# A change to a kernel

A Trainium2 kernel in raw Bass. Each change is traced through the code before it is run; then its result is given, and at the end why.

## The inputs

From the reference program:

~~~python
kernel_name = 'mk_xattn_ffn_d1_seqx_r4_a3f61a'
~~~

The reference program's inputs, by name, type and shape:

~~~text
x: float32 [2, 1024, 256]
ctx_1024: float32 [2, 64, 256]
L0_xattn_Wq: float32 [256, 16, 64]
L0_xattn_Wk: float32 [256, 16, 64]
L0_xattn_Wv: float32 [256, 16, 64]
L0_xattn_Wth1: float32 [16, 16]
L0_xattn_Wth2: float32 [16, 16]
L0_xattn_Wo: float32 [16, 64, 256]
L0_ffn_centroids: float32 [8, 256]
L0_ffn_ln_g: float32 [256]
L0_ffn_ln_b: float32 [256]
L0_ffn_w1: float32 [8, 256, 1024]
L0_ffn_b1: float32 [8, 1024]
L0_ffn_w2: float32 [8, 1024, 256]
L0_ffn_b2: float32 [8, 256]
~~~

## The kernel

This version passes the check below. Parts that the changes do not touch are left out, as marked.

~~~python
import concourse.bass as bass
from concourse import mybir
from contextlib import ExitStack
P = 128
B, Q, C = 2, 1024, 256
K, H, D = 64, 16, 64
T = B * Q // P
CC = C // P
HD = H * D
K8 = 8
KG = K // K8
GROUPS = B * KG
COLS = H * K
E, F = 8, 1024
FC = F // P
CAP = B * Q // E
# ... lines 17 to 25 left out
LO = 16
EPS = 1e-5
WARM = 12
TAKEN = -3.0e38
# ... lines 30 to 36 stand in the diff
    rows_dram = nc.dram_tensor("rows_scratch", (B * Q, 2 * C), f32, kind="Internal").ap()
    with ExitStack() as top:
        def sb(name, shape, dt=f32, ctx=top):
# ... lines 40 to 46 stand in the diff
        exp_r = sb("exp_r", [LO, P], f32r)
        tri_b = sb("tri_b", [P, P], bf16)
        ones_b = sb("ones_b", [P, 4 * P], bf16)
        cent = sb("cent", [P, CC, E])
        gbs = sb("gbs", [P, 2, CC])
        b1s = sb("b1s", [P, E * FC])
        b2s = sb("b2s", [P, E, C])
        mhalf = sb("mhalf", [P, T])
        ident = cst[:, C_ID:C_ID + P]
        iota = cst[:, C_IOTA:C_IOTA + LO]
        tok = cst[:, C_TOK:C_TOK + T]
        smask = cst[:, C_SM:C_SM + LO]
# ... lines 59 to 64 stand in the diff
        G = sb("G", [P, GB, ST, 2 * C])
        yF = sb("yF", [P, CC, CAP])
        yT = sb("yT", [P, 2, 2, CC, CAP], f32r)
        hT = sb("hT", [P, 2, FC, CAP])
        sb("rest_of_factors", [P, 2 * B * CC * COLS + 2 * GROUPS * C - 2 * GB * ST * C - 5 * CC * CAP - 2 * FC * CAP])
# ... lines 70 to 77 stand in the diff
        bst2 = sb("bst2", [P, 2, 6])
        mv2 = sb("mv2", [P, 2, 2])
        sc = sb("sc", [P, 2, 8])
        S = sb("S", [P, E, T])
        M = sb("M", [P, NT, T])
# ... lines 83 to 91 left out
        Hoh = sb("Hoh", [P, T, LO])
        Htk = sb("Htk", [P, T, LO], f32r)
# ... lines 94 to 110 stand in the diff
        w1s = sb("w1s", [P, 2, CC, F])
        w2s = sb("w2s", [P, 2, FC, C])
        with ExitStack() as tiles:
            pr = sb("pr", [P, 2, COLS], f32, tiles)
            pT = sb("pT", [P, 2, 2, COLS], f32r, tiles)
            x1 = sb("x1", [P, 2, C], f32, tiles)
# ... lines 117 to 128 stand in the diff
        s_pv, s_x1, s_bn2, s_mv2 = sem("attn_made"), sem("x1_made"), sem("x1_stats"), sem("x1_mean_var")
        s_ln, s_yn, s_res = sem("ln_steps"), sem("yn_made"), sem("residual_made")
        s_row = [sem("row_stored_even"), sem("row_stored_odd")]
        s_yT, s_yTs, s_scp, s_sc = sem("yn_transposed"), sem("ynT_copied"), sem("scores_in_psum"), sem("scores_made")
        r_m, r_tr, r_cnt, r_tot = sem("masked_scores"), sem("scores_spread"), sem("counted"), sem("totals_made")
        r_j, r_int, r_neg, r_bits, r_cand = (sem("r_" + n) for n in ("sum", "sum_int", "neg", "bits", "cand"))
        r_ge, r_inc, r_rank, r_sel = sem("r_ge"), sem("r_inc"), sem("r_rank"), sem("r_sel")
        r_slt, r_slot, r_hl, r_pen1, r_pen, r_mpre = (sem("r_" + n) for n in ("slt", "slot", "hl", "pen1", "pen", "mpre"))
        r_loh, r_hoh, r_htk, r_init = sem("r_loh"), sem("r_hoh"), sem("r_htk"), sem("r_init")
        r_R, r_Rt, r_Rx, r_Rxm = sem("r_R"), sem("r_Rt"), sem("r_Rx"), sem("r_Rxm")
        r_idx = sem("r_idx")
        e_w1 = [sem("w1_even"), sem("w1_odd")]
        e_w1h, e_w1l = sem("w1_high"), sem("w1_rest")
        e_w2 = [sem("w2_even"), sem("w2_odd")]
        e_g = [sem(f"gathered{i}") for i in range(GB * ST)]
# ... lines 144 to 147 left out
        def wait(eng, s, val):
            if isinstance(val, int) and val <= 0:
                return
            eng.wait_ge(s, val)
        def wait_alone(eng, s, val):
            wait(eng, s, val)
            if not isinstance(val, int):
                eng.nop(nofuse=True)
        def steps(eng, first, loop_from, loop_to, last, step):
            for i in range(first, loop_from):
                step(i, i % 2)
            with eng.Fori(loop_from, loop_to - 1, 2) as i:
                step(i, loop_from % 2)
                step(i + 1, 1 - loop_from % 2)
            for i in range(loop_to, last):
                step(i, i % 2)
        def live(t, n=T):
            return not isinstance(t, int) or 0 <= t < n
        def searches(k):
# ... lines 167 to 184 stand in the diff
                wait(eng, s_evD, (f + 1) // 2)
            else:
                wait(eng, s_evD, MIXED // 2 + f - MIXED + 1)
        def copy_fill(f, copy):
# ... lines 189 to 209 stand in the diff
        @block.sync
        def _(sp):
# ... lines 212 to 239 stand in the diff
                sp.dma_start(w1s[:, v], w1[e].rearrange("(c p) f -> p c f", p=P)).then_inc(e_w1[v], 16)
                sp.wait_ge(e_o, ST * (e - 1))
# ... lines 242 to 258 stand in the diff
                    wait(pool, s_exp, t + 1)
                    wait_alone(pool, s_rc, t + 1)
                    p4 = pr[:, v, :].rearrange("p (g i k) -> p g i k", g=KG, i=H)
                    pool_mul = nc.gpsimd.tensor_tensor(
                        p4, p4, rs[:, v, :].unsqueeze(1).unsqueeze(3).to_broadcast([P, KG, H, K8]), ALU.mult)
                    pool_mul.then_inc(s_pn, 1)
# ... lines 265 to 295 stand in the diff
                    pool.wait_ge(r_R, e)
                nc.gpsimd.tensor_tensor(Htk[:], Hoh[:], tok.unsqueeze(2).to_broadcast([P, T, LO]), ALU.mult).then_inc(r_htk, 1)
# ... lines 298 to 307 left out
            def w1_rest(e, v, part):
                if part == 0:
                    pool.wait_ge(e_w1h, e + 1)
                c, half = part // 2, slice(part % 2 * F // 2, (part % 2 + 1) * F // 2)
# ... lines 312 to 318 left out
            def bias(e):
# ... lines 320 to 330 left out
            for k in range(SLOTS):
# ... lines 332 to 339 left out
                if 0 <= e < E:
# ... lines 341 to 343 left out
                    bias(e)
                    y_rest(e, v)
            for i in range(GB * ST):
# ... lines 347 to 381 stand in the diff
                    wait(act, s_pv, t - 1)
# ... lines 383 to 414 stand in the diff
                if e >= 2:
                    act.wait_ge(e_h, FC // 2 * (e - 1))
                nc.scalar.activation(w1p[:, 0, v], w1s[:, v], ACT.Copy).then_inc(e_w1h, 1)
            def rows(e, v):
                act.wait_ge(e_gT, e + 1)
                if e > 0:
                    act.wait_ge(e_yl, CC * e)
                if e >= 2:
                    act.wait_ge(e_h, FC // 2 * (e - 1))
                for c in range(CC):
                    for to in (yF[:, c, :], yT[:, 0, v, c, :]):
                        nc.scalar.activation(to, bank[0][:, c * CAP:(c + 1) * CAP], ACT.Identity,
                                             scale=gbs[:, 0, c:c + 1], bias=gbs[:, 1, c:c + 1]).then_inc(e_yT, 1)
            def hidden(e, v, g):
# ... lines 429 to 431 left out
                for h in range(2):
                    f = 2 * g + h
# ... lines 434 to 439 stand in the diff
            nc.scalar.activation(exp_r[:], expand, ACT.Copy).then_inc(r_init, 1)
            for k in range(SLOTS):
# ... lines 442 to 445 left out
                if 0 <= u < E:
                    act.wait_ge(r_R, u + 1)
                    nc.scalar.activation(Rt[:], bank[3][0:LO, 0:LO], ACT.Copy).then_inc(r_Rt, 1)
# ... lines 449 to 456 left out
        def _(dve):
            nc.vector.memset(ones_b[:], 1.0).then_inc(s_ones, 1)
# ... lines 459 to 476 stand in the diff
                        nc.vector.tensor_tensor(mix[:, o], wrep[:, o, :].unsqueeze(2).to_broadcast([P, H, K8]),
                                                cst[:, C_I8:C_I8 + K8].unsqueeze(1).to_broadcast([P, H, K8]),
# ... lines 479 to 515 stand in the diff
                    wait(dve, s_x1, t + 1)
                    nc.vector.bn_stats(bst2[:, v, :], x1[:, v, :]).then_inc(s_bn2, 1)
                t = s - 1
                if live(t):
                    v = par(t, u, 1)
                    wait(dve, s_exp, t + 1)
                    nc.vector.tensor_reduce(sm[:, v, :], pr[:, v, :].rearrange("p (g i k) -> p i g k", g=KG, i=H),
                                            AX.XY, ALU.add).then_inc(s_sum, 1)
                t = s - 2
                if live(t):
# ... lines 526 to 528 left out
                    nc.vector.tensor_tensor(pT[:, 1, v, q], bank[4][:], pT[:, 0, v, q].bitcast(f32),
                                            ALU.subtract).then_inc(s_pTs, 1)
# ... lines 531 to 535 left out
                    nc.vector.reciprocal(rs[:, v, :], sm[:, v, :]).then_inc(s_rc, 1)
                t = s - 3
# ... lines 538 to 544 stand in the diff
                    v = par(t, u, 2)
                    q = slice(512, 1024)
                    wait(dve, s_pTh, 2 * t + 2)
                    nc.vector.tensor_tensor(pT[:, 1, v, q], bank[5][:], pT[:, 0, v, q].bitcast(f32),
                                            ALU.subtract).then_inc(s_pTs, 1)
# ... lines 550 to 572 stand in the diff
            nc.vector.memset(bank[3][:, V_PEN:V_PEN + T], 0.0).then_inc(r_init, 1)
            ones_v, pen, Mpre = bank[3][:, V_ONE:V_ONE + 2 * T], bank[3][:, V_PEN:V_PEN + T], bank[3][:, V_MPRE:V_MPRE + T]
            slt_v, slot = bank[3][:, V_SLT:V_SLT + T], bank[3][:, V_SLOT:V_SLOT + T].bitcast(i32)
            shl = [bank[3][:, V_SHL + h * T:V_SHL + (h + 1) * T].bitcast(i32) for h in range(2)]
# ... lines 577 to 695 left out
        def _(pe):
            def mm(out_, l, r, start, stop):
                return nc.tensor.matmul(out_, l, r, start=start, stop=stop)
            def mm3(out_, l, r, start, stop):
                mm(out_, l(0), r(0), start, False)
                mm(out_, l(0), r(1), False, False)
                return mm(out_, l(1), r(0), False, stop)
            pe.wait_ge(s_ones, 1)
            for _ in range(WARM):
                mm(bank[7][:], ones_b[:, 0:P], ones_b[:], True, True)
            pe.wait_ge(s_in["ctx"], 16)
            f = 0
            for w, name in ((wk_s, "wk"), (wv_s, "wv")):
                pe.wait_ge(s_in[name], 16)
                for g in range(2):
                    for j in range(4):
                        for c in range(CC):
                            last = mm(bank[f][:, j * P:(j + 1) * P], w[:, c, (4 * g + j) * P:(4 * g + j + 1) * P],
# ... lines 714 to 729 stand in the diff
            for side in range(2):
                for g in range(8):
                    wait_copied(pe, max(f - 8, 11 + 8 * side))
                    for h in range(2):
                        for c in range(CC):
                            last = nc.tensor.transpose(bank[f % 8][:, h * C + c * P:h * C + (c + 1) * P],
                                                       AB[:, side, c, 2 * g + h, :, :].rearrange("p h k -> p (h k)"), ident)
                    last.then_inc(s_fill, 1)
# ... lines 738 to 745 stand in the diff
                        k, c = g // 4 * KG + g % 2 * 4 + j, g % 4 // 2
                        last = mm(fill_bank(f)[:, j * P:(j + 1) * P], ABT[:, 0, k, c * P:(c + 1) * P], mix_s, True, True)
                else:
                    for j in range(2):
                        last = mm(fill_bank(f)[:, j * C:(j + 1) * C], mix_s, ABT[:, 1, 2 * g + j, :], True, True)
# ... lines 751 to 773 stand in the diff
                        for j in range(4):
                            q = (4 * g + j) * P
                            last = nc.tensor.transpose(bank[4 + g][:, j * P:(j + 1) * P], pr[:, v, q:q + P], ident)
                        last.then_inc(s_pT, 1)
# ... lines 778 to 815 stand in the diff
                    wait(pe, s_x1, t)
                    for g in range(KG):
                        wait(pe, s_pTs, 2 * t + g // 4 + 1)
                        last = mm3(bank[6][:, 0:C], lambda i: pT[:, i, v, g * P:(g + 1) * P],
# ... lines 820 to 825 stand in the diff
            def spread_scores(k):
                pe.wait_ge(r_m, k + 1)
                for j in range(T2):
                    col = M[:].rearrange("p n (s j) -> p j (n s)", j=T2)[:, j, :]
                    last = nc.tensor.transpose(search_bank(k)[:, j * P:(j + 1) * P], col, ident)
                last.then_inc(r_tr, 1)
            def total(k, r):
                pe.wait_ge(r_cnt, ROUNDS * k + r + 1)
                mm(search_bank(k)[:, A_TOT:A_TOT + NT], cntb[:].to_broadcast([P, P]), oh_b[:], True, True).then_inc(r_tot, 1)
            def ranks(k):
# ... lines 836 to 839 left out
                mm(rank, ones_b[:, 0:P], INC[:], False, True).then_inc(r_rank, 1)
            def tokens(k):
                pe.wait_ge(r_htk, k + 1)
                pe.wait_ge(r_loh, k + 1)
                for t in range(T):
                    last = mm(bank[3][0:LO, 0:LO], Loh[:, t, :], Htk[:, t, :], t == 0, t == T - 1)
# ... lines 846 to 849 left out
            def rows(e):
# ... lines 851 to 853 left out
                for a in range(ST):
                    pe.wait_ge(e_g[ST * b + a], 16 * (e // GB + 1))
                    for c in range(CC):
                        last = nc.tensor.transpose(bank[0][:, c * CAP + a * P:c * CAP + (a + 1) * P],
# ... lines 858 to 899 left out
            for k in range(SLOTS):
# ... lines 901 to 915 left out
                if searches(k):
                    ranks(k)
# ... lines 918 to 924 stand in the diff
    from concourse import mybir as mb
    from concourse.bass_utils import run_bass_kernel_spmd as run
    a = {k: np.asarray(v) for k, v in inputs.items()}
    g, b = a["L0_ffn_ln_g"], a["L0_ffn_ln_b"]
    consts = np.zeros((P, C_END), np.float32)
# ... lines 930 to 949 left out
    for r in range(DIRECT + 1, ROUNDS + 1, 2):
        ic[:, r] ^= BASE_BITS
# ... lines 952 to 957 stand in the diff
        "wv": a["L0_xattn_Wv"].reshape(C, HD),
        "wo": a["L0_xattn_Wo"].reshape(HD, C),
        "wth1": a["L0_xattn_Wth1"],
        "wth2T": a["L0_xattn_Wth2"].T,
# ... lines 962 to 978 left out
~~~

## The check

Each version is built for the chip and then run in the instruction-level simulator with its race detector on. The run must end, and the outputs must be finite and agree with the reference within bounds. A version can fail by a data race, a semaphore race, a deadlock, NaN or inf, wrong values, a read of memory that it has not written, or a refusal by the build. The simulator fills memory that was never written with NaN and refuses most reads of bytes that still belong to an earlier tile. The race detector takes semaphore waits and drains, with what follows from them, as order. Queue order serves between TensorE's matmuls and transposes, except in the row-tile case below; on another engine it does not order a compute instruction's write after an earlier compute instruction's read, whatever the distance. It also counts as data races, when nothing orders them, two engines on one PSUM bank and 32-partition quadrant, reads included; two matmuls from different row tiles of one tiling mode into one bank and quadrant; and two Pool instructions in which different Q7 cores both read or both write the same 16 partitions, the cores being counted from each operand's start partition. A wait on an engine's compute instruction covers its earlier compute instructions. Most reads of SBUF or PSUM bytes last written under another tensor's name are refused, padding included.

## Change 1, to the kernel above

~~~diff
--- before.py
+++ after.py
@@ -30,7 +30,7 @@
 C_ID, C_TRI, C_I8, C_IOTA, C_TOK, C_SM, C_EX, C_W, C_OH, C_END = 0, 128, 256, 264, 280, 296, 312, 440, 568, 584
 V_ONE, V_PEN, V_MPRE, V_SLT, V_SLOT, V_SHL = 64, 96, 112, 128, 144, 160
 A_TOT, A_RANK, A_CAND, A_BITS, A_NEG, A_SHI = 256, 288, 336, 338, 340, 342
-def build(nc, x, ctxT, wqT, wk, wv, wo, wth1, wth2T, centT, gb, w1, b1, w2, b2, consts, iconsts, out):
+def build(nc, x, xT, ctxT, wqT, wk, wv, wo, wth1, wth2T, centT, gb, w1, b1, w2, b2, consts, iconsts, out):
     f32, f32r, bf16, i32 = mybir.dt.float32, mybir.dt.float32r, mybir.dt.bfloat16, mybir.dt.int32
     ALU, ACT, AX = mybir.AluOpType, mybir.ActivationFunctionType, mybir.AxisListType
     ds = bass.ds
@@ -40,7 +40,8 @@
             return ctx.enter_context(nc.sbuf_tensor(name, shape, dt))
         def sem(name):
             return top.enter_context(nc.semaphore(name))
-        bank = [top.enter_context(nc.psum_tensor(f"bank{i}", [P, 512], f32)) for i in range(8)]
+        pair = [top.enter_context(nc.psum_tensor(f"pair{i}", [P, 1024], f32)) for i in range(4)]
+        bank = [pair[i // 2][:, i % 2 * 512:(i % 2 + 1) * 512] for i in range(8)]
         cst = sb("cst", [P, C_END])
         ics = sb("ics", [P, ROUNDS + 1], i32)
         oh_b = sb("oh_b", [P, NT], bf16)
@@ -59,6 +60,12 @@
         expand = cst[0:LO, C_EX:C_EX + P]
         step_w = cst[:, C_W:C_W + ROUNDS * NT].rearrange("p (r j) -> p r j", r=ROUNDS)
         xs = sb("xs", [P, T, C])
+        xTs = sb("xTs", [P, CC, B * Q])
+        wneg = sb("wneg", [P, HD // P])
+        inv_c = sb("inv_c", [P, P])
+        gcent = sb("gcent", [P, CC, E])
+        gcen0 = sb("gcen0", [P, CC, E])
+        bcent = sb("bcent", [P, E])
         with ExitStack() as attention:
             Am = sb("Am", [P, 2, B, CC, COLS], f32r, attention)
             Bm = sb("Bm", [P, 2, GROUPS, C], f32r, attention)
@@ -70,8 +77,6 @@
         bst = sb("bst", [P, T, 6])
         mv1 = sb("mv1", [P, T, 2])
         r1 = sb("r1", [P, T])
-        nmr = sb("nmr", [P, T])
-        mxh = sb("mxh", [P, 2, 2, H])
         mx = sb("mx", [P, 2, H])
         sm = sb("sm", [P, 2, H])
         rs = sb("rs", [P, 2, H])
@@ -94,17 +99,16 @@
         Rt = sb("Rt", [LO, LO], f32r)
         Rx = sb("Rx", [P, LO])
         idx = sb("idx", [P, E, ST], i32)
-        xn = sb("xn", [P, 2, C])
-        xnT = sb("xnT", [P, 2, 2, C], f32r)
+        xTp = sb("xTp", [P, 2, 2, C], f32r)
         with ExitStack() as prep:
             wrep = sb("wrep", [P, 2, H], f32, prep)
             mix = sb("mix", [P, 2, H, K8], f32, prep)
-            ctx_s = sb("ctx_s", [P, CC, B * K], f32, prep)
-            wqT_s = sb("wqT_s", [P, HD // P, C], f32, prep)
-            wo_s = sb("wo_s", [P, HD // P, C], f32, prep)
-            kvT = sb("kvT", [P, 2, HD // P, 2, B * K], f32, prep)
             AB = sb("AB", [P, 2, CC, GROUPS, H, K8], f32, prep)
             with ExitStack() as early:
+                ctx_s = sb("ctx_s", [P, CC, B * K], f32, early)
+                wqT_s = sb("wqT_s", [P, HD // P, C], f32, early)
+                wo_s = sb("wo_s", [P, HD // P, C], f32, early)
+                kvT = sb("kvT", [P, 2, HD // P, B * K], f32, early)
                 wk_s = sb("wk_s", [P, CC, HD], f32, early)
                 wv_s = sb("wv_s", [P, CC, HD], f32, early)
             ABT = sb("ABT", [P, 2, GROUPS, C], f32, prep)
@@ -117,12 +121,13 @@
             row = sb("row", [P, 2, 2 * C], f32, tiles)
             yTs = sb("yTs", [P, 2, C], f32, tiles)
         w1p = sb("w1p", [P, 2, 2, CC, F], f32r)
-        s_in = {n: sem("in_" + n) for n in ("cst", "ctx", "wk", "wv", "wq", "wo", "rep", "small", "x")}
-        s_consts, s_ones, s_zero, s_mix = sem("consts_made"), sem("ones_made"), sem("zeros_made"), sem("mix_made")
+        s_in = {n: sem("in_" + n) for n in ("cst", "ctx", "wk", "wv", "wq0", "wq1", "wo", "rep", "small", "x", "xT", "b2")}
+        s_consts, s_ones, s_mix = sem("consts_made"), sem("ones_made"), sem("mix_made")
         s_fill, s_evA, s_evD = sem("bank_filled"), sem("filled_copied_act"), sem("filled_copied_dve")
         s_bn1, s_mv1, s_ve1, s_r1 = sem("x_stats"), sem("x_mean_var"), sem("x_var_eps"), sem("x_rstd")
-        s_nmr, s_xn, s_xT = sem("x_minus_mean_rstd"), sem("xn_made"), sem("xn_transposed")
-        s_xTh, s_xTs = sem("xnT_high"), sem("xnT_rest")
+        s_wm, s_wcA, s_wcD = sem("wq_mean"), sem("wq_centred_act"), sem("wq_centred_dve")
+        s_xTh, s_xTs = sem("xT_high"), sem("xT_rest")
+        s_gc, s_gm, s_cent = sem("gain_centroids"), sem("their_means"), sem("centred_centroids")
         s_lg, s_mx, s_sub, s_exp = sem("logits_made"), sem("max_made"), sem("max_subtracted"), sem("exp_made")
         s_sum, s_rc, s_pn = sem("sum_made"), sem("recip_made"), sem("probs_made")
         s_pT, s_pTh, s_pTs = sem("probs_transposed"), sem("probsT_high"), sem("probsT_rest")
@@ -167,18 +172,25 @@
             return 0 <= k < E - 1
         def par(t, u, lag):
             return (u - lag) % 2
-        A_FIRST, A_LOOP, A_LOOP_END, A_LAST = -2, 7, 13, T + 7
+        A_FIRST, A_LOOP, A_LOOP_END, A_LAST = -1, 5, 15, T + 4
         SLOTS = E + 3
         W1_PARTS = 4
         def search_bank(k):
             return bank[6 + k % 2]
         def state(k, col):
             return bank[7 - k % 2][:, col:col + 1].bitcast(i32)
-        MIXED, LATE, FILLS = 36, 46, 52
+        MIXED, LATE, FILLS = 36, 44, 52
+        MIXED_BANK = (4, 5, 6, 7, 2, 3, 4, 5, 6, 7, 4, 5, 4, 5, 6, 7)
         def late(s):
-            return {0: range(LATE, LATE + 3), 1: range(LATE + 3, FILLS)}.get(s, ()) if isinstance(s, int) else ()
+            return {0: range(LATE, LATE + 4), 1: range(LATE + 4, FILLS)}.get(s, ()) if isinstance(s, int) else ()
         def fill_bank(f):
-            return bank[f % 8 if f < LATE else 4 + (f - LATE) % 3]
+            return bank[f % 8 if f < MIXED else MIXED_BANK[f - MIXED]]
+        def bank_before(f):
+            b = MIXED_BANK[f - MIXED]
+            return max(n for n in range(f) if (n % 8 if n < MIXED else MIXED_BANK[n - MIXED]) == b)
+        def mixed_side(f):
+            n = f - MIXED
+            return n // 4 % 2, n // 8 * 4 + n % 4
         def wait_copied(eng, f):
             if f < MIXED:
                 wait(eng, s_evA, f // 2 + 1)
@@ -189,21 +201,19 @@
             src = bank[f % 8]
             if f < 4:
                 side, g = f // 2, f % 2
-                for o in range(2):
-                    q = slice(o * D, (o + 1) * D)
-                    last = copy(kvT[q, side, 4 * g:4 * g + 4, o, :], src[q].rearrange("p (j n) -> p j n", j=4),
-                                1.0 if side else D ** -0.5)
+                last = copy(kvT[:, side, 4 * g:4 * g + 4, :], src.rearrange("p (j n) -> p j n", j=4),
+                            1.0 if side else D ** -0.5)
             elif f < 20:
                 side, g = (f - 4) // 8, (f - 4) % 8
-                cc, h = g // 4, g % 4 * 4
-                last = copy(AB[:, side, cc, :, h:h + 4, :].rearrange("p g h k -> p h g k"),
+                cc, h = g // 4, g % 4 // 2 * 8 + g % 2
+                last = copy(AB[:, side, cc, :, h:h + 7:2, :].rearrange("p g h k -> p h g k"),
                             src[:].rearrange("p (h g k) -> p h g k", h=4, g=GROUPS), 1.0)
             else:
                 side, g = (f - 20) // 8, (f - 20) % 8
                 last = copy(ABT[:, side, 2 * g:2 * g + 2, :], src[:].rearrange("p (g c) -> p g c", g=2), 1.0)
             return last
         def mixed(f, part):
-            side, g = (f - MIXED) // 8, (f - MIXED) % 8
+            side, g = mixed_side(f)
             if side == 0:
                 return Am[:, part, g // 4, g % 4 // 2, (g % 2) * 512:(g % 2 + 1) * 512]
             return Bm[:, part, 2 * g:2 * g + 2, :].rearrange("p g c -> p (g c)")
@@ -212,28 +222,31 @@
             sp.dma_start(ctx_s[:], ctxT.rearrange("(c p) n -> p c n", p=P)).then_inc(s_in["ctx"], 16)
             sp.dma_start(wk_s[:], wk.rearrange("(c p) n -> p c n", p=P)).then_inc(s_in["wk"], 16)
             sp.dma_start(wv_s[:], wv.rearrange("(c p) n -> p c n", p=P)).then_inc(s_in["wv"], 16)
-            sp.dma_start(wqT_s[:], wqT.rearrange("(j p) n -> p j n", p=P)).then_inc(s_in["wq"], 16)
+            for h in range(2):
+                sp.dma_start(wqT_s[:, 4 * h:4 * h + 4, :],
+                             wqT.rearrange("(j p) n -> p j n", p=P)[:, 4 * h:4 * h + 4, :]).then_inc(s_in[f"wq{h}"], 16)
             sp.dma_start(cst[:], consts).then_inc(s_in["cst"], 16)
             sp.dma_start(wo_s[:], wo.rearrange("(j p) n -> p j n", p=P)).then_inc(s_in["wo"], 16)
             sp.dma_start(xs[:], x.rearrange("(t p) c -> p t c", p=P)).then_inc(s_in["x"], 16)
+            sp.dma_start(xTs[:], xT.rearrange("(c p) n -> p c n", p=P)).then_inc(s_in["xT"], 16)
             sp.dma_start(ics[:], iconsts).then_inc(s_in["small"], 16)
             sp.dma_start(cent[:], centT.rearrange("(c p) e -> p c e", p=P)).then_inc(s_in["small"], 16)
             sp.dma_start(gbs[:], gb.rearrange("p (a c) -> p a c", a=2)).then_inc(s_in["small"], 16)
             sp.dma_start(b1s[:], b1).then_inc(s_in["small"], 16)
-            sp.dma_start(b2s[:], b2.unsqueeze(0).to_broadcast([P, E, C])).then_inc(s_in["small"], 16)
             sp.wait_ge(s_fill, FILLS)
             wait_copied(sp, FILLS - 1)
+            sp.dma_start(b2s[:], b2.unsqueeze(0).to_broadcast([P, E, C])).then_inc(s_in["b2"], 16)
             for e in range(2):
                 sp.dma_start(w1s[:, e], w1[e].rearrange("(c p) f -> p c f", p=P)).then_inc(e_w1[e], 16)
                 sp.dma_start(w2s[:, e], w2[e].rearrange("(c p) f -> p c f", p=P)).then_inc(e_w2[e], 16)
             def store_row(s, u):
-                t = s - 5
-                if live(t):
-                    v = par(t, u, 5)
+                t = s - 4
+                if live(t):
+                    v = par(t, u, 4)
                     wait(sp, s_yn, t + 1)
                     wait(sp, s_res, t + 1)
                     sp.dma_start(rows_dram[ds(t * P, P), :], row[:, v, :]).then_inc(s_row[v], 16)
-            steps(sp, A_FIRST, A_LOOP, A_LOOP_END, A_LAST + 1, store_row)
+            steps(sp, A_FIRST, A_LOOP, A_LOOP_END, A_LAST, store_row)
             for e in range(2, E):
                 v = e % 2
                 sp.wait_ge(e_w1l, W1_PARTS * (e - 1))
@@ -242,17 +255,28 @@
                 sp.dma_start(w2s[:, v], w2[e].rearrange("(c p) f -> p c f", p=P)).then_inc(e_w2[v], 16)
         @block.gpsimd
         def _(pool):
-            for o in range(2):
-                nc.gpsimd.memset(kvT[o * D:(o + 1) * D, :, :, 1 - o, :], 0.0).then_inc(s_zero, 1)
-                pool.wait_ge(s_zero, o + 1)
             for o, src in ((0, wth1), (1, wth2T)):
                 for k in range(K8):
                     pool.dma_start(wrep[k:P:K8, o, :], src).then_inc(s_in["rep"], 16)
             nc.gpsimd.memset(mhalf[:], -0.5).then_inc(s_consts, 1)
-            pool.wait_ge(s_consts, 1)
-            pool.wait_ge(s_ve1, 1)
-            nc.gpsimd.tensor_tensor(r1[:], r1[:], mhalf[:], ALU.pow).then_inc(s_r1, 1)
+            nc.gpsimd.memset(inv_c[:], 1.0 / C).then_inc(s_consts, 1)
+            pool.wait_ge(s_consts, 2)
+            pool.wait_ge(s_in["xT"], 16)
+            def x_root(h):
+                half = slice(h * T // 2, (h + 1) * T // 2)
+                pool.wait_ge(s_ve1, h + 1)
+                nc.gpsimd.tensor_tensor(r1[:, half], r1[:, half], mhalf[:, half], ALU.pow).then_inc(s_r1, 1)
             def attn(s, u):
+                t = s + 1
+                if live(t):
+                    v = par(t, u, -1)
+                    wait(pool, s_xTh, t + 1)
+                    wait(pool, s_lg, t - 1)
+                    nc.gpsimd.tensor_tensor(xTp[:, 1, v, :].rearrange("p (c n) -> p c n", c=CC), xTs[:, :, ds(t * P, P)],
+                                            xTp[:, 0, v, :].bitcast(f32).rearrange("p (c n) -> p c n", c=CC),
+                                            ALU.subtract).then_inc(s_xTs, 1)
+                if isinstance(s, int) and s in (-1, 0):
+                    x_root(s + 1)
                 t = s - 1
                 if live(t):
                     v = par(t, u, 1)
@@ -265,31 +289,24 @@
                 t = s - 3
                 if live(t):
                     v = par(t, u, 3)
-                    c = [sc[:, v, n:n + 1] for n in range(8)]
+                    col = [sc[:, v, n:n + 1] for n in range(7)]
                     m, var = mv2[:, v, 0:1], mv2[:, v, 1:2]
                     wait(pool, s_mv2, t + 1)
                     wait(pool, s_yn, t - 1)
+                    wait(pool, s_sc, t - 1)
                     wait_alone(pool, s_res, t - 1)
-                    n = 9 * t
-                    nc.gpsimd.tensor_scalar(c[0], var, 1.0, EPS, ALU.mult, ALU.add).then_inc(s_ln, 1)
-                    wait_alone(pool, s_ln, n + 1)
-                    nc.gpsimd.tensor_tensor(c[1], c[0], mhalf[:, 0:1], ALU.pow).then_inc(s_ln, 1)
+                    n = 5 * t
+                    nc.gpsimd.tensor_scalar(col[0], var, 1.0, EPS, ALU.mult, ALU.add).then_inc(s_ln, 1)
+                    nc.gpsimd.tensor_scalar(col[1], var, 1.0 + EPS, EPS * EPS, ALU.mult, ALU.add).then_inc(s_ln, 1)
                     wait_alone(pool, s_ln, n + 2)
-                    nc.gpsimd.tensor_scalar(c[2], var, c[1], c[1], ALU.mult, ALU.mult).then_inc(s_ln, 1)
+                    nc.gpsimd.tensor_tensor(sc[:, v, 2:4], sc[:, v, 0:2], mhalf[:, 0:2], ALU.pow).then_inc(s_ln, 1)
                     wait_alone(pool, s_ln, n + 3)
-                    nc.gpsimd.tensor_scalar(c[3], c[2], 1.0, EPS, ALU.mult, ALU.add).then_inc(s_ln, 1)
-                    wait_alone(pool, s_ln, n + 4)
-                    nc.gpsimd.tensor_tensor(c[4], c[3], mhalf[:, 0:1], ALU.pow).then_inc(s_ln, 1)
-                    wait_alone(pool, s_ln, n + 5)
-                    nc.gpsimd.tensor_scalar(c[5], c[4], c[1], 1.0, ALU.mult, ALU.mult).then_inc(s_ln, 1)
-                    wait_alone(pool, s_ln, n + 6)
-                    nc.gpsimd.tensor_scalar(c[6], m, c[5], -1.0, ALU.mult, ALU.mult).then_inc(s_ln, 1)
-                    nc.gpsimd.tensor_scalar(c[7], m, c[1], -1.0, ALU.mult, ALU.mult).then_inc(s_ln, 1)
-                    nc.gpsimd.tensor_scalar(c[3], c[1], 1.0, 1.0, ALU.mult, ALU.add).then_inc(s_ln, 1)
+                    nc.gpsimd.tensor_scalar(sc[:, v, 4:6], sc[:, v, 2:4], m, -1.0, ALU.mult, ALU.mult).then_inc(s_ln, 1)
+                    nc.gpsimd.tensor_scalar(col[6], col[2], 1.0, 1.0, ALU.mult, ALU.add).then_inc(s_ln, 1)
             steps(pool, A_FIRST, A_LOOP, A_LOOP_END, A_LAST, attn)
             for v in range(2):
                 pool.wait_ge(s_row[v], 16 * T // 2)
-            pool.wait_ge(s_in["small"], 80)
+            pool.wait_ge(s_in["b2"], 16)
             def token_rows(e):
                 pool.wait_ge(r_hoh, e + 1)
                 if e > 0:
@@ -347,35 +364,37 @@
                 pool.wait_ge(e_out[i], 16 * E // GB)
         @block.scalar
         def _(act):
-            def normalize(t, v):
-                nc.scalar.activation(xn[:, v, :], xs[:, ds(t, 1), :].rearrange("p t c -> p (t c)"), ACT.Identity,
-                                     scale=r1[:, ds(t, 1)], bias=nmr[:, ds(t, 1)]).then_inc(s_xn, 1)
             def mixed_high(f):
                 act.wait_ge(s_fill, f + 1)
                 nc.scalar.activation(mixed(f, 0), fill_bank(f)[:], ACT.Copy).then_inc(s_evA, 1)
+            def centre(h):
+                act.wait_ge(s_wm, 2 * h + 2)
+                for j in (4 * h + 2, 4 * h + 3):
+                    nc.scalar.activation(wqT_s[:, j, :], wqT_s[:, j, :], ACT.Identity, bias=wneg[:, j:j + 1]).then_inc(s_wcA, 1)
             for f in range(LATE):
-                if f == MIXED:
-                    act.wait_ge(s_nmr, 1)
-                    normalize(0, 0)
-                    normalize(1, 1)
+                if f == 2:
+                    centre(0)
+                    centre(1)
                 if f >= MIXED:
                     mixed_high(f)
                 elif f % 2 == 0:
                     act.wait_ge(s_fill, f + 1)
                     copy_fill(f, lambda to, src, scale: nc.scalar.activation(to, src, ACT.Copy, scale=scale)).then_inc(s_evA, 1)
-            act.wait_ge(s_in["small"], 80)
+            act.wait_ge(s_in["xT"], 16)
             def attn(s, u):
                 t = s + 1
                 if live(t):
                     v = par(t, u, -1)
-                    wait(act, s_xT, t + 1)
                     wait(act, s_lg, t - 1)
-                    nc.scalar.activation(xnT[:, 0, v, :], bank[7][:, 0:C], ACT.Copy).then_inc(s_xTh, 1)
+                    nc.scalar.activation(xTp[:, 0, v, :].rearrange("p (c n) -> p c n", c=CC), xTs[:, :, ds(t * P, P)],
+                                         ACT.Copy).then_inc(s_xTh, 1)
                 t = s - 1
                 if live(t):
                     v = par(t, u, 1)
-                    wait(act, s_sub, 2 * t + 2)
-                    nc.scalar.activation(pr[:, v, :], pr[:, v, :], ACT.Exp).then_inc(s_exp, 1)
+                    if isinstance(s, int) and s in (1, 4):
+                        act.wait_ge(s_r1, 1 if s == 1 else 2)
+                    wait(act, s_sub, t + 1)
+                    nc.scalar.activation(pr[:, v, :], pr[:, v, :], ACT.Exp, scale=r1[:, ds(t, 1)]).then_inc(s_exp, 1)
                 t = s - 2
                 if live(t):
                     v = par(t, u, 2)
@@ -383,32 +402,25 @@
                     for g in range(2):
                         wait(act, s_pT, 2 * t + g + 1)
                         nc.scalar.activation(pT[:, 0, v, g * 512:(g + 1) * 512], bank[4 + g][:], ACT.Copy).then_inc(s_pTh, 1)
-                t = s + 2
-                if live(t) and not (isinstance(s, int) and s < 0):
-                    wait(act, s_xT, t - 1)
-                    normalize(t, par(t, u, -2))
                 for f in late(s):
                     mixed_high(f)
                 t = s - 4
                 if live(t):
                     v = par(t, u, 4)
-                    wait(act, s_ln, 9 * t + 7)
+                    wait(act, s_ln, 5 * t + 4)
                     wait(act, s_x1, t + 1)
                     wait(act, s_row[v], 16 * (t // 2))
-                    wait(act, s_yT, t - 1)
-                    nc.scalar.activation(row[:, v, 0:C], x1[:, v, :], ACT.Identity, scale=sc[:, v, 5:6],
-                                         bias=sc[:, v, 6:7]).then_inc(s_yn, 1)
-                    wait(act, s_ln, 9 * t + 9)
-                    nc.scalar.activation(row[:, v, C:], x1[:, v, :], ACT.Identity, scale=sc[:, v, 3:4],
-                                         bias=sc[:, v, 7:8]).then_inc(s_res, 1)
-                t = s - 5
-                if live(t):
-                    v = par(t, u, 5)
+                    nc.scalar.activation(row[:, v, 0:C], x1[:, v, :], ACT.Identity, scale=sc[:, v, 3:4],
+                                         bias=sc[:, v, 5:6]).then_inc(s_yn, 1)
+                    wait(act, s_ln, 5 * t + 5)
+                    nc.scalar.activation(row[:, v, C:], x1[:, v, :], ACT.Identity, scale=sc[:, v, 6:7],
+                                         bias=sc[:, v, 4:5]).then_inc(s_res, 1)
+                t = s - 3
+                if live(t):
+                    v = par(t, u, 3)
                     wait(act, s_yT, t + 1)
                     wait(act, s_scp, t - 1)
-                    for c in range(CC):
-                        nc.scalar.activation(yTs[:, v, c * P:(c + 1) * P], bank[7][:, c * P:(c + 1) * P], ACT.Identity,
-                                             scale=gbs[:, 0, c:c + 1], bias=gbs[:, 1, c:c + 1]).then_inc(s_yTs, 1)
+                    nc.scalar.activation(yTs[:, v, :], bank[7][:, 0:C], ACT.Copy).then_inc(s_yTs, 1)
             steps(act, A_FIRST, A_LOOP, A_LOOP_END, A_LAST, attn)
             def w1_high(e, v):
                 act.wait_ge(e_w1[v], 16 * (e // 2 + 1))
@@ -434,6 +446,7 @@
                     nc.scalar.activation(hT[:, v, f, :], bank[1 + g % 2][:, h * CAP:(h + 1) * CAP], ACT.Gelu_apprx_tanh,
                                          bias=b1s[:, e * FC + f:e * FC + f + 1]).then_inc(e_hs, 1)
             act.wait_ge(s_in["cst"], 16)
+            act.wait_ge(s_in["small"], 64)
             act.wait_ge(s_sc, T)
             for v in range(2):
                 act.wait_ge(s_row[v], 16 * T // 2)
@@ -459,18 +472,35 @@
             def mixed_rest(f):
                 dve.wait_ge(s_evA, MIXED // 2 + f - MIXED + 1)
                 nc.vector.tensor_tensor(mixed(f, 1), fill_bank(f)[:], mixed(f, 0).bitcast(f32), ALU.subtract).then_inc(s_evD, 1)
+            def centre(h):
+                q = slice(4 * h, 4 * h + 4)
+                dve.wait_ge(s_in[f"wq{h}"], 16)
+                nc.vector.tensor_reduce(wneg[:, q], wqT_s[:, q, :], AX.X, ALU.add).then_inc(s_wm, 1)
+                dve.wait_ge(s_wm, 2 * h + 1)
+                nc.vector.tensor_scalar(wneg[:, q], wneg[:, q], -1.0 / C, None, ALU.mult).then_inc(s_wm, 1)
+                dve.wait_ge(s_wm, 2 * h + 2)
+                for j in (4 * h, 4 * h + 1):
+                    nc.vector.tensor_scalar(wqT_s[:, j, :], wqT_s[:, j, :], wneg[:, j:j + 1], None, ALU.add).then_inc(s_wcD, 1)
+            def x_stats(t):
+                dve.wait_ge(s_in["x"], 16)
+                nc.vector.bn_stats(bst[:, t, :], xs[:, t, :]).then_inc(s_bn1, 1)
+            def x_variance(h):
+                for t in range(h * T // 2, (h + 1) * T // 2):
+                    dve.wait_ge(s_bn1, t + 1)
+                    nc.vector.bn_aggr(mv1[:, t, :], bst[:, t, :]).then_inc(s_mv1, 1)
+                dve.wait_ge(s_mv1, (h + 1) * T // 2)
+                half = slice(h * T // 2, (h + 1) * T // 2)
+                nc.vector.tensor_scalar(r1[:, half], mv1[:, half, 1], EPS, None, ALU.add).then_inc(s_ve1, 1)
             for f in range(LATE):
                 if f >= MIXED:
                     mixed_rest(f)
                 elif f % 2 == 1:
                     dve.wait_ge(s_fill, f + 1)
                     copy_fill(f, lambda to, src, scale: nc.vector.tensor_scalar(to, src, scale, None, ALU.mult)).then_inc(s_evD, 1)
-                if f in (11, 15):
-                    dve.wait_ge(s_in["x"], 16)
-                    for t in range(T // 2):
-                        t += T // 2 if f == 15 else 0
-                        nc.vector.bn_stats(bst[:, t, :], xs[:, t, :]).then_inc(s_bn1, 1)
-                if f == 15:
+                if f == 1:
+                    centre(0)
+                    centre(1)
+                if f == 5:
                     dve.wait_ge(s_in["cst"], 16)
                     dve.wait_ge(s_in["rep"], 16 * 2 * K8)
                     for o in range(2):
@@ -479,37 +509,32 @@
                                                 ALU.mult).then_inc(s_mix, 1)
                     nc.vector.tensor_copy(tri_b[:], cst[:, C_TRI:C_TRI + P]).then_inc(s_mix, 1)
                     nc.vector.tensor_copy(oh_b[:], cst[:, C_OH:C_OH + NT]).then_inc(s_mix, 1)
-                if f == 19:
-                    for t in range(T):
-                        dve.wait_ge(s_bn1, t + 1)
-                        nc.vector.bn_aggr(mv1[:, t, :], bst[:, t, :]).then_inc(s_mv1, 1)
-                    dve.wait_ge(s_mv1, T)
-                    nc.vector.tensor_scalar(r1[:], mv1[:, :, 1], EPS, None, ALU.add).then_inc(s_ve1, 1)
-                if f == 29:
-                    dve.wait_ge(s_r1, 1)
-                    nc.vector.scalar_tensor_tensor(nmr[:], mv1[:, :, 0], -1.0, r1[:], ALU.mult, ALU.mult).then_inc(s_nmr, 1)
+                if 21 <= f < MIXED and f % 2 == 1:
+                    x_stats((f - 21) // 2)
+                if f == MIXED - 1:
+                    x_variance(0)
+                if MIXED <= f < MIXED + T // 2:
+                    x_stats(T // 2 + f - MIXED)
+            x_variance(1)
             def attn(s, u):
                 t = s - 3
                 if live(t):
                     v = par(t, u, 3)
                     wait(dve, s_pv, t + 1)
+                    wait(dve, s_yT, t - 1)
                     wait(dve, s_yn, t - 1)
                     wait(dve, s_res, t - 1)
                     nc.vector.tensor_tensor(x1[:, v, :], bank[6][:, 0:C],
                                             xs[:, ds(t, 1), :].rearrange("p t c -> p (t c)"), ALU.add).then_inc(s_x1, 1)
-                t = s - 7
-                if live(t):
+                t = s - 4
+                if live(t):
+                    v = par(t, u, 4)
+                    wait(dve, s_ln, 5 * t + 3)
                     wait(dve, s_scp, t + 1)
                     if not live(s - 3):
                         wait(dve, s_pv, T)
-                    nc.vector.tensor_copy(S[:, :, ds(t, 1)].rearrange("p e t -> p (e t)"),
-                                          bank[6][:, C:C + E]).then_inc(s_sc, 1)
-                t = s + 1
-                if live(t):
-                    v = par(t, u, -1)
-                    wait(dve, s_xTh, t + 1)
-                    nc.vector.tensor_tensor(xnT[:, 1, v, :], bank[7][:, 0:C], xnT[:, 0, v, :].bitcast(f32),
-                                            ALU.subtract).then_inc(s_xTs, 1)
+                    nc.vector.scalar_tensor_tensor(S[:, :, ds(t, 1)].rearrange("p e t -> p (e t)"), bank[6][:, C:C + E],
+                                                   sc[:, v, 3:4], bcent[:], ALU.mult, ALU.add).then_inc(s_sc, 1)
                 t = s - 3
                 if live(t):
                     v = par(t, u, 3)
@@ -538,7 +563,7 @@
                 if live(t):
                     v = par(t, u, 3)
                     wait(dve, s_bn2, t + 1)
-                    wait_alone(dve, s_ln, 9 * (t - 1))
+                    wait_alone(dve, s_ln, 5 * (t - 1))
                     nc.vector.bn_aggr(mv2[:, v, :], bst2[:, v, :]).then_inc(s_mv2, 1)
                 t = s - 2
                 if live(t):
@@ -550,23 +575,28 @@
                 t = s
                 if live(t):
                     v = par(t, u, 0)
-                    lg = [bank[2 * v][:], bank[2 * v + 1][:]]
                     wait(dve, s_lg, t + 1)
-                    for g in range(2):
-                        nc.vector.tensor_reduce(mxh[:, v, g, :], lg[g].rearrange("p (g i k) -> p i g k", i=H, k=K8),
-                                                AX.XY, ALU.max).then_inc(s_mx, 1)
-                    wait(dve, s_mx, 3 * t + 2)
-                    nc.vector.tensor_tensor(mx[:, v, :], mxh[:, v, 0, :], mxh[:, v, 1, :], ALU.max).then_inc(s_mx, 1)
-                    wait(dve, s_mx, 3 * t + 3)
+                    nc.vector.tensor_reduce(mx[:, v, :], pair[v][:].rearrange("p (g i k) -> p i g k", i=H, k=K8),
+                                            AX.XY, ALU.max).then_inc(s_mx, 1)
+                    wait(dve, s_mx, t + 1)
                     wait(dve, s_pT, 2 * (t - 1))
-                    for g in range(2):
-                        nc.vector.tensor_tensor(
-                            pr[:, v, g * 512:(g + 1) * 512].rearrange("p (g i k) -> p g i k", i=H, k=K8),
-                            lg[g].rearrange("p (g i k) -> p g i k", i=H, k=K8),
-                            mx[:, v, :].unsqueeze(1).unsqueeze(3).to_broadcast([P, KG // 2, H, K8]),
-                            ALU.subtract).then_inc(s_sub, 1)
+                    nc.vector.tensor_tensor(pr[:, v, :].rearrange("p (g i k) -> p g i k", i=H, k=K8),
+                                            pair[v][:].rearrange("p (g i k) -> p g i k", i=H, k=K8),
+                                            mx[:, v, :].unsqueeze(1).unsqueeze(3).to_broadcast([P, KG, H, K8]),
+                                            ALU.subtract).then_inc(s_sub, 1)
                 for f in late(s):
                     mixed_rest(f)
+                if isinstance(s, int) and s == 1:
+                    dve.wait_ge(s_in["small"], 64)
+                    for c in range(CC):
+                        nc.vector.tensor_scalar(gcen0[:, c, :], cent[:, c, :], gbs[:, 0, c:c + 1], None,
+                                                ALU.mult).then_inc(s_gc, 1)
+                if isinstance(s, int) and s == 2:
+                    dve.wait_ge(s_gm, 2)
+                    for c in range(CC):
+                        nc.vector.tensor_tensor(gcent[:, c, :], gcen0[:, c, :], bank[7][:, C:C + E],
+                                                ALU.subtract).then_inc(s_cent, 1)
+                    nc.vector.tensor_copy(bcent[:], bank[7][:, C + E:C + 2 * E]).then_inc(s_cent, 1)
             steps(dve, A_FIRST, A_LOOP, A_LOOP_END, A_LAST, attn)
             dve.wait_ge(s_sc, T)
             nc.vector.memset(bank[3][:, V_ONE:V_ONE + 2 * T], 1.0).then_inc(r_init, 1)
@@ -714,16 +744,21 @@
                                       ctx_s[:, c, :], c == 0, c == CC - 1)
                     last.then_inc(s_fill, 1)
                     f += 1
-            pe.wait_ge(s_zero, 2)
-            for side, (w, name) in enumerate(((wqT_s, "wq"), (wo_s, "wo"))):
-                pe.wait_ge(s_in[name], 16)
+            for side, w in enumerate((wqT_s, wo_s)):
+                if side == 1:
+                    pe.wait_ge(s_in["wo"], 16)
                 wait_copied(pe, 1 + 2 * side)
                 for c in range(CC):
                     if f >= 8:
                         wait_copied(pe, f - 5)
                     for m in range(HD // P):
-                        last = mm(bank[(f + m // 2) % 8][:, m % 2 * 2 * P:(m % 2 + 1) * 2 * P],
-                                  w[:, m, c * P:(c + 1) * P], kvT[:, side, m].rearrange("p o n -> p (o n)"), True, True)
+                        if side == 0 and c == 0 and m % 4 == 0:
+                            pe.wait_ge(s_wcA, m // 2 + 2)
+                            pe.wait_ge(s_wcD, m // 2 + 2)
+                        for o in range(2):
+                            q = slice(o * D, (o + 1) * D)
+                            last = mm(bank[(f + m // 4 * 2 + o) % 8][:, m % 4 * P:(m % 4 + 1) * P],
+                                      w[q, m, c * P:(c + 1) * P], kvT[q, side, m, :], True, True)
                     last.then_inc(s_fill, 4)
                     f += 4
             pe.wait_ge(s_in["cst"], 16)
@@ -738,8 +773,8 @@
                     f += 1
             pe.wait_ge(s_mix, 4)
             def mixed_fill(f):
-                side, g = (f - MIXED) // 8, (f - MIXED) % 8
-                wait_copied(pe, max(f - (8 if f < LATE else 3), 27 + 8 * side))
+                side, g = mixed_side(f)
+                wait_copied(pe, max(bank_before(f), 27 + 8 * side))
                 mix_s = mix[:, side].rearrange("p h k -> p (h k)")
                 if side == 0:
                     for j in range(4):
@@ -751,23 +786,12 @@
                 last.then_inc(s_fill, 1)
             for f in range(MIXED, LATE):
                 mixed_fill(f)
-            pe.wait_ge(s_in["small"], 80)
-            wait_copied(pe, MIXED + 3)
             def attn(s, u):
-                t = s + 1
-                if live(t):
-                    v = par(t, u, -1)
-                    wait(pe, s_xn, t + 1)
-                    wait(pe, s_xTs, t)
-                    wait(pe, s_yTs, 2 * (s - 5))
-                    for c in range(CC):
-                        last = nc.tensor.transpose(bank[7][:, c * P:(c + 1) * P], xn[:, v, c * P:(c + 1) * P], ident)
-                    last.then_inc(s_xT, 1)
                 t = s - 2
                 if live(t):
                     v = par(t, u, 2)
                     if isinstance(t, int) and t == 0:
-                        wait_copied(pe, FILLS - 1)
+                        wait_copied(pe, FILLS - 3)
                     wait(pe, s_pn, t + 1)
                     for g in range(2):
                         wait(pe, s_pTs, 2 * (t - 1) + g + 1)
@@ -778,38 +802,39 @@
                 t = s
                 if live(t):
                     v = par(t, u, 0)
-                    if isinstance(t, int) and t == 0:
-                        wait_copied(pe, LATE - 1)
+                    if isinstance(t, int) and t in (0, 1):
+                        wait_copied(pe, MIXED + (3, 5)[t])
+                    if isinstance(t, int) and t == 8:
+                        wait_copied(pe, FILLS - 1)
                     wait(pe, s_xTs, t + 1)
-                    wait(pe, s_sub, 2 * (t - 1))
+                    wait(pe, s_sub, t - 1)
                     for g in range(2):
                         for c in range(CC):
-                            last = mm3(bank[2 * v + g][:], lambda i: xnT[:, i, v, c * P:(c + 1) * P],
+                            last = mm3(bank[2 * v + g][:], lambda i: xTp[:, i, v, c * P:(c + 1) * P],
                                        lambda i: Am[:, i, ds(t // (T // B), 1), c, g * 512:(g + 1) * 512].rearrange(
                                            "p b n -> p (b n)"), c == 0, c == CC - 1)
                     last.then_inc(s_lg, 1)
                 for f in late(s):
                     mixed_fill(f)
-                t = s - 5
-                if live(t):
-                    v = par(t, u, 5)
-                    wait(pe, s_yn, t + 1)
-                    if live(s + 1):
-                        wait(pe, s_xTs, s + 2)
-                    else:
-                        wait(pe, s_yTs, 2 * t)
+                t = s - 3
+                if live(t):
+                    v = par(t, u, 3)
+                    wait(pe, s_x1, t + 1)
+                    wait(pe, s_yTs, t)
                     for c in range(CC):
-                        last = nc.tensor.transpose(bank[7][:, c * P:(c + 1) * P], row[:, v, c * P:(c + 1) * P], ident)
+                        last = nc.tensor.transpose(bank[7][:, c * P:(c + 1) * P], x1[:, v, c * P:(c + 1) * P], ident)
                     last.then_inc(s_yT, 1)
-                t = s - 6
-                if live(t):
-                    v = par(t, u, 6)
-                    wait(pe, s_yTs, 2 * t + 2)
-                    wait(pe, s_x1, min(s - 2, T) if isinstance(s, int) else s - 2)
-                    wait(pe, s_sc, t)
+                if isinstance(s, int) and s == 2:
+                    wait_copied(pe, FILLS - 1)
+                    pe.wait_ge(s_gc, CC)
+                    pe.wait_ge(s_consts, 2)
                     for c in range(CC):
-                        last = mm(bank[6][:, C:C + E], yTs[:, v, c * P:(c + 1) * P], cent[:, c, :], c == 0, c == CC - 1)
-                    last.then_inc(s_scp, 1)
+                        last = mm(bank[7][:, C:C + E], inv_c[:], gcen0[:, c, :], c == 0, c == CC - 1)
+                    last.then_inc(s_gm, 1)
+                    for c in range(CC):
+                        last = mm(bank[7][:, C + E:C + 2 * E], gbs[:, 1, c:c + 1].to_broadcast([P, P]), cent[:, c, :],
+                                  c == 0, c == CC - 1)
+                    last.then_inc(s_gm, 1)
                 t = s - 2
                 if live(t):
                     v = par(t, u, 2)
@@ -820,6 +845,16 @@
                                    lambda i: Bm[:, i, ds(t // (T // B) * KG + g, 1), :].rearrange("p g c -> p (g c)"),
                                    g == 0, g == KG - 1)
                     last.then_inc(s_pv, 1)
+                t = s - 3
+                if live(t):
+                    v = par(t, u, 3)
+                    if isinstance(t, int) and t == 0:
+                        pe.wait_ge(s_cent, 3)
+                    wait(pe, s_yTs, t + 1)
+                    wait(pe, s_sc, t)
+                    for c in range(CC):
+                        last = mm(bank[6][:, C:C + E], yTs[:, v, c * P:(c + 1) * P], gcent[:, c, :], c == 0, c == CC - 1)
+                    last.then_inc(s_scp, 1)
             steps(pe, A_FIRST, A_LOOP, A_LOOP_END, A_LAST, attn)
             pe.wait_ge(s_sc, T)
             pe.wait_ge(r_init, 3)
@@ -918,7 +953,7 @@
                 expert_part(k, 9)
                 if searches(k + 1):
                     spread_scores(k + 1)
-_NAMES = ["x", "ctxT", "wqT", "wk", "wv", "wo", "wth1", "wth2T", "centT", "gb", "w1", "b1", "w2", "b2", "consts", "iconsts"]
+_NAMES = ["x", "xT", "ctxT", "wqT", "wk", "wv", "wo", "wth1", "wth2T", "centT", "gb", "w1", "b1", "w2", "b2", "consts", "iconsts"]
 def kernel(**inputs):
     import numpy as np
     import concourse.bacc as bacc
@@ -952,6 +987,7 @@
     iconsts = ic.astype(np.uint32).view(np.int32)
     arrays = {
         "x": a["x"].reshape(B * Q, C),
+        "xT": a["x"].reshape(B * Q, C).T,
         "ctxT": a["ctx_1024"].reshape(B * K, C).T,
         "wqT": a["L0_xattn_Wq"].transpose(1, 2, 0).reshape(HD, C),
         "wk": a["L0_xattn_Wk"].reshape(C, HD),
~~~

### Trace

1. Hunks in order.
- `build` gains `xT`. PSUM becomes four `pair` tensors, with `bank` as their halves.
- New SBUF tensors: `xTs`, `wneg`, `inv_c`, `gcent`, `gcen0`, `bcent`, `xTp`. `xn`, `nmr` and `mxh` go.
- `ctx_s`, `wqT_s`, `wo_s` and a halved `kvT` move into `early`, behind `AB`.
- Semaphores: `wq0`, `wq1`, `xT`, `b2`, `s_wm`, `s_wcA`, `s_wcD`, `s_gc`, `s_gm`, `s_cent`.
- The loop runs 5..15 and `LATE` is 44. `MIXED_BANK`, `bank_before` and `mixed_side` are new.
- `copy_fill` gets a new head mapping.
- SP: the `wq` load is split, `b2s` has its own semaphore, and the row lag is 4.
- Pool: no zero fill, the `xTp` remainder, `x_root`, a five-step LayerNorm.
- ACT: `centre`, `xTp` high part, scaled Exp, plain `yTs` copy.
- DVE: `centre`, statistics moved, one-pass max, `gcent`/`bcent`.
- PE: row-tiled factor matmuls, new bank waits, `x1` transposed into bank 7, centroid matmuls.

2. `ABT` is allocated after `early` closes. If it reuses that space from the start, its 32 KiB cover `ctx_s`, `wqT_s`, `wo_s`, `kvT` and part of `wk_s`. The first `ABT` write is copy 20, after `s_fill` 21, and that increment follows all factor matmuls in PE order. ACT and DVE have each waited on their `centre` results through PE. The reuse is ordered.

3. Row tiles. `o=0` uses partitions 0-63 and `o=1` uses 64-127. The bank is `f + m//4*2 + o`, so within one `c` the two tiles use banks of different parity. `f` is 4, 8, 12, 16, always even, so even banks take `o=0` and odd banks take `o=1` throughout.
Head of bank `f+2a+o`, slot j: 2(4a+j)+o = 8a+o+2j. The copy has `g%4 = 2a+o` and `h = 8a+o`, and `h:h+7:2` gives four heads. For h=9 the slice end is 16, inside H. The mapping agrees.
Bank reuse: at f=4 banks 4-7 are fresh. At f=8, `wait_copied(pe, 3)` covers the copies of banks 0-3.

4. Centring. PE waits `s_wcA` and `s_wcD` ≥ 2 at m=0 and ≥ 4 at m=4, matching j=0..3 and j=4..7. ACT's `centre` waits `s_wm` 2h+2, which follows DVE's reduce over the same rows. DVE runs `centre` after copy 1 and ACT before copy 2. Fills 0-3 need only DMAs, so no cycle forms.

5. Mixed fills. The banks are f36-39: 4,5,6,7; f40-41: 2,3; f42-45: 4,5,6,7; f46-51: 4,5,4,5,6,7. `mixed_side` gives 36-39 `Am` batch 0, 40-43 `Bm` groups 0-7, 44-47 `Am` batch 1, 48-51 `Bm` groups 8-15.
For f ≥ 36, `wait_copied` waits on `s_evD`, and `mixed_rest` itself waits on ACT.
- f=36 waits max(28, 27) = 28. For f < MIXED this covers `s_evA` 15 and `s_evD` 14, that is all copies through 28.
- Logits t=0 write banks 0-1 after copy 39, which covers copies 32 and 33. DVE's copy 39 follows its copy 33, and ACT's copy 39 follows its copy 32.
- t=1 writes banks 2-3 after copy 41.
- The transposes at t=0 write banks 4-5 after copy 49, their last fill.

6. PV at t=0 (s=2) writes bank 6, last filled by f=50. Before it stands the `s == 2` block with `wait_copied(pe, FILLS - 1)`, so banks 6 and 7 are free. `Bm` groups 0-7 are copied as well.

7. Bank 7 at s=2 and s=3. At s=2 PE writes columns 256-271 in two groups. DVE waits `s_gm` 2 and then reads them three times, incrementing `s_cent` up to 3.
At s=3 (t=0) PE transposes `x1` into `bank[7][:, 0:256]` after only `wait(pe, s_x1, t + 1)` and `wait(pe, s_yTs, t)`, and the latter is dropped for 0. Is this write ordered after DVE's reads? DVE's reads end its step 2, and its `x1` add for t=0 opens step 3 and increments `s_x1` to 1. A wait on an engine's compute instruction covers its earlier compute instructions, so `s_x1` ≥ 1 closes it. ACT's read of bank 7 follows `s_yT`.
`gcen0` is written at s=1 and read by DVE at s=2 after `s_gm`, which follows `s_gc`. `s_in["small"]` reaches 64 from four DMAs.

8. Bank 6 in steady state. PE step s writes PV(s-2) to columns 0:256, then scores(s-3) to 256:264. DVE step s reads PV(s-3) for `x1`, then scores(s-4).
- PV(t) carries `wait(pe, s_x1, t)`, which covers the `x1(t-1)` read.
- Scores(t') waits `s_sc ≥ t'`, which covers the score read of t'-1.

Take s=5. DVE reads PV(2) after `s_pv` 3 only. PV(2) was written in PE step 4, and right after it PE writes scores(1) into bank 6. That write waits `s_yTs` 2 and `s_sc` 1.
DVE's `x1(2)` add waits `s_pv` 3, `s_yT` 1, `s_yn` 1 and `s_res` 1. The wait `s_scp` 2 comes only afterwards, before the score read. `s_yn` 1 is ACT step 4's row(0), which precedes `yTs(1)` on ACT, so it carries nothing about scores(1). The `x1(2)` read is therefore not after the scores(1) write.
The other direction: `s_sc` 1 comes from DVE step 4, and `s_yTs` 2 from ACT step 4 after `s_yT` 2, which follows `s_x1` 2. None of these involves `x1(2)`, which would be `s_x1` 3.
Could DVE's earlier step 4 already have waited on scores(1)? It waits `s_scp` 1 (scores(0)), `s_lg` 5 and `s_pT` 6, all issued earlier in PE step 4. Its other printed waits are on `s_exp`, `s_pTh`, `s_bn2` and `s_ln`. A few DVE lines of that step are left out, but the printed text holds no wait on `s_scp` 2.
The old code placed the score matmul before PV and guarded it with `wait(pe, s_x1, min(s - 2, T) ...)`. That wait was removed, and the matmul moved behind the `s_pv` increment.
The first instance is s=3: PE writes PV(1), then scores(0), while DVE's `x1(1)` at step 4 waits only `s_pv` 2. Its other waits are 0 and are dropped. The Trainium skill, page "PSUM — Partial Sum Buffer", states that two engines on one bank and quadrant collide even at disjoint columns. This pair is an unordered TensorE write and VectorE read on bank 6, on all four quadrants.

9. The next collision candidate is PV(s-2) against DVE's score read (s-4) in the same step. PV(3) at s=5 waits `s_x1` 3, but the score read of t=1 follows that add on DVE. PV also waits `s_pTs` 7, from later in DVE step 5, which covers the read.

10. Remaining places.
- `s_ln` counts 5 per tile, and the waits 5t+3, 5t+4 and 5t+5 match the writers of columns 3, 5 and 6/4.
- `r1` second half: Exp at s=4 waits `s_r1` 2, ahead of t=8.
- `xTp` high part at slot v waits `s_lg` t-1, which covers Pool's earlier read through `s_xTs`.
- Arithmetic: centred `wqT` removes the mean, and the positive `r1` scales after the max subtraction. The double rstd is (var(1+eps)+eps²)^-0.5, which matches `col[1]`.
- Space: `xTs` adds 16 KiB, while `kvT` halving and the move into `early` save more in `prep`. The total cannot be formed because tensors are left out.
- The two-bank PSUM read by DVE fits the Trainium skill's note in "Advanced Engine Details and Errata" that trn2 reads several banks in one instruction.

11. Weighing. Shapes, counts and arithmetic close, and no deadlock was found. The unordered pair in step 8 holds on every schedule, because no semaphore links scores(0) and `x1(1)`, and it repeats every tile. A space refusal is possible but not shown. The forecast is a PSUM bank conflict on bank 6, reported as a data race.

Verdict before the run: it fails with a data race (chance of passing: 7 in 100).

### Result

The version failed with a data race.

~~~text
PsumBankConflict: PSUM bank conflict (core 0): DVE READ(pair3) and the earlier PE WRITE(pair3) both use PSUM bank 6, partitions 0-31, and nothing orders them: the earlier instruction is PE instruction #340 and engine DVE is only synchronized with PE instructions through #338.
Prior Instruction I-2770 :  PE Matmult out=[dt.float32@pair3_set+256:[[1024, 128], [1, 8]]] in=[dt.float32@gcent_set+8:[[16, 128], [1, 8]], dt.float32@yTs_set+128:[[512, 128], [1, 128]]] start_tensor_calc=False stop_tensor_calc=True tile_size=(128, 128) tile_position=(0, 0)  update:S[scores_in_psum]++1
Current Instruction I-1316 : DVE TensorTensor wait:S[attn_made]>=2 out=[dt.float32@x1_set+256:[[512, 128], [1, 256]]] in=[dt.float32@pair3_set:[[1024, 128], [1, 256]], dt.float32@xs_set+256:[[4096, 128], [1, 256]]] op=AluOpType.add  update:S[x1_made]++1
~~~

## Trying a fix

Step 8 found this fault. PE #340 is the closing matmul of scores(0), and DVE I-1316 is the `x1(1)` add with `attn_made` >= 2, hence only #338. The add needs `s_scp` >= t as well; `s_pv` itself must precede the score matmul.

~~~diff
--- before.py
+++ after.py
@@ -522,4 +522,5 @@
                     v = par(t, u, 3)
                     wait(dve, s_pv, t + 1)
+                    wait(dve, s_scp, t)
                     wait(dve, s_yT, t - 1)
                     wait(dve, s_yn, t - 1)
~~~

PE issues PV(t) and then scores(t-1) in its step t+2, so `s_scp` >= t puts both before the `x1(t)` read. Scores(t-1) needs only `s_sc` t-1 and `s_yTs` t, both from steps no later than t+2, so no cycle forms before DVE step t+3. Later bank 6 writes already wait for `s_x1`, `s_sc` or `s_pTs`. The remaining risk is a fault in the later phases, hidden so far, or wrong values. Chance of passing: 82 in 100.

The patched version passed the check.

The run confirms that `wait(dve, s_scp, t)` closes the reported pair and hid no second fault in the simulator; the patched version was not run on a chip. It cures the fault. It gives up the overlap of ACT's `yTs` copy and the score matmul for t-1 with the add for t.

"Scores(t-1) needs only": scores(0) also waits on `s_cent` 3. "Must precede": scores issued before PV, with a wait on `s_x1`, would serve too.

## Why change 1 failed

The rule is the one that the Trainium skill, "PSUM — Partial Sum Buffer", gives: two engines on one bank and quadrant collide even at disjoint columns. Before the change the score matmul stood before PV, behind `wait(pe, s_x1, min(s - 2, T) ...)`, and `s_pv` covered it. A chip would be harmed whenever the two accesses overlap in time, with `PSUM_COLLISION` and wrong read data (not run).

The trace in hindsight. Step 8 decided it. Three of its statements are false and change nothing. "DVE reads PV(2) after `s_pv` 3 only": that add also waits on `s_yT` 1, `s_yn` 1 and `s_res` 1, as the step itself lists later. "All issued earlier in PE step 4": `s_scp` 1 comes from PE step 3; only `s_lg` 5 and `s_pT` 6 come from step 4. "Its other printed waits are on `s_exp`, `s_pTh`, `s_bn2` and `s_ln`": DVE step 4 also waits on `s_pv` 2, `s_x1` 2 and `s_mx` 5. Two earlier slips are as harmless: in step 3 bank 7 is not fresh, since the `WARM` matmuls wrote it on PE, and in step 4 fills 0-3 need `s_ones` from DVE's first memset besides the DMAs.

Step 8 noted left-out DVE lines, and step 10 could not form the space total. The first result settles both: nothing ordered the pair, and the build accepted the kernel.

To carry over. When a matmul is moved behind the instruction that increments a consumer's semaphore, or loses a wait, list every other engine's access to its PSUM bank and 32-partition quadrants, disjoint columns included. Check that semaphore waits or drains, with what follows from them, order each pair in one direction.
